# A change to a kernel

A Trainium2 kernel in raw Bass. Each change is traced through the code before it is run; then its result is given, and at the end why.

## The inputs

From the reference program:

~~~python
kernel_name = 'mk_sandwich_d1_jaxref_r8_1efdc5'
~~~

The reference program's inputs, by name, type and shape:

~~~text
L0_attn_in_sequence_bwc: float32 [2, 2048, 128]
L0_attn_projection_1nck: float32 [1, 16, 128, 8]
L0_attn_halves: float32 [16, 28]
L0_attn_diagonals_nk: float32 [16, 8]
L0_attn_mixer_w: float32 [128, 128]
L0_attn_mixer_b: float32 [128]
L0_ffn_gate_w: float32 [8, 128]
L0_ffn_beta: float32 [8]
L0_ffn_gate_proj_w: float32 [8, 128, 256]
L0_ffn_up_proj_w: float32 [8, 128, 256]
L0_ffn_down_proj_w: float32 [8, 256, 128]
L0_ffn_shared_gate_w: float32 [1, 128, 256]
L0_ffn_shared_up_w: float32 [1, 128, 256]
L0_ffn_shared_down_w: float32 [1, 256, 128]
~~~

## The kernel

This version passes the check below. Parts that the changes do not touch are left out, as marked.

~~~python
from contextlib import ExitStack
import concourse.bass as bass
from concourse import mybir
F32 = mybir.dt.float32
F32R = mybir.dt.float32r
BF16 = mybir.dt.bfloat16
I32 = mybir.dt.int32
U32 = mybir.dt.uint32
ALU = mybir.AluOpType
ACT = mybir.ActivationFunctionType
AX = mybir.AxisListType
P = 128
G = 4
EPS = 1e-5
TOPK = 2
def build_sandwich(nc, x, proj, halves, diag, mixer_w, mixer_b, gate_w, beta,
                   wg, wu, wd, sg, su, sd, out):
    B, W, C = x.shape
    H, K = diag.shape
    E, _, M = wg.shape
    MC = M // P
    TPB = W // P
    TILES = B * TPB
    QS = TPB // G
    STEPS = B * QS
    T = B * W
    assert C == P and H * K == P and B == 2 and TOPK * M == 4 * P
    REGION = T + P
    ROW = P + 4
    EMPTY_REGION = E * REGION
    UNROLL = 12
    SLOTS = -(-((TOPK * T + E * (P - 1)) // P) // UNROLL) * UNROLL
    NOWHERE = TOPK * T
    x_v = x.rearrange("b (p j) c -> p b j c", p=P)
    out_v = out.rearrange("b (p j) c -> p b j c", p=P)
    with ExitStack() as ctx:
        def sb(name, shape, dt=F32):
            return ctx.enter_context(nc.sbuf_tensor(name, shape, dt))
        def sem(name):
            return ctx.enter_context(nc.semaphore(name))
        rows_d = nc.dram_tensor("expert_rows", [EMPTY_REGION + P, ROW], F32).ap()
        res_d = nc.dram_tensor("expert_results", [TOPK * T, C], F32).ap()
        res_v = res_d.rearrange("(k p t) c -> p k t c", k=TOPK, p=P)
        X = sb("X", [P, B, TPB, C])
        xnT = sb("xnT", [P, B, TPB * P])
        x1 = sb("x1", [P, B, TPB, C])
        ysh = sb("ysh", [P, B, TPB, C])
        ids = sb("ids", [P, TOPK, B, TPB], I32)
# ... lines 49 to 51 left out
        down = sb("down", [P, E + 1, MC, C])
        ident = sb("ident", [P, P])
        headmask = sb("headmask", [P, H, K])
        below = sb("below", [P, P], BF16)
        ones_b = sb("ones_b", [P, P], BF16)
        iota8 = sb("iota8", [P, E])
        centre = sb("centre", [P, P])
        ones_row = sb("ones_row", [1, P])
        iota_t = sb("iota_t", [1, SLOTS])
# ... lines 61 to 67 stand in the diff
        mix = sb("mix", [P, C])
        mixT = sb("mixT", [P, C])
        mixb = sb("mixb", [P, 1])
        mixb_c = sb("mixb_c", [P, 1])
        ucomp = sb("ucomp", [P, K])
        dcomp = sb("dcomp", [P, 1])
        ubig = sb("ubig", [P, P])
        udiag = sb("udiag", [P, P])
        iddiag = sb("iddiag", [P, P])
        metric = sb("metric", [P, P])
        LT = sb("LT", [P, P])
        gw = sb("gw", [E, C])
        gwT = sb("gwT", [P, E])
        gw_hi = sb("gw_hi", [P, 2, E], F32R)
        gw_lo = sb("gw_lo", [P, 2, E], F32R)
        beta_sb = sb("beta_sb", [1, E])
        beta_row = sb("beta_row", [1, G, 2, E])
        S_sb = [sb(f"S_sb{b}", [P, P]) for b in range(B)]
        T1 = [sb(f"T1_{b}", [P, P]) for b in range(B)]
        Gm = [sb(f"Gm{b}", [P, P]) for b in range(B)]
        R_sb = [sb(f"R_sb{b}", [P, P]) for b in range(B)]
        A_sb = [sb(f"A_sb{b}", [P, P]) for b in range(B)]
        xn = [sb(f"xn{u}", [P, G, C]) for u in range(2)]
        st = [sb(f"st{u}", [P, G, 6]) for u in range(2)]
        mv = [sb(f"mv{u}", [P, G, 2]) for u in range(2)]
# ... lines 93 to 106 left out
        src = [sb(f"src{u}", [P, TOPK, G, ROW]) for u in range(2)]
# ... lines 108 to 112 left out
        mask = sb("mask", [P, G + 1, E], BF16)
# ... lines 114 to 116 left out
        carry = sb("carry", [P, E])
# ... lines 118 to 125 left out
        past = sb("past", [1, SLOTS, E])
        past_s = sb("past_s", [1, SLOTS, E])
        exp_f = sb("exp_f", [1, SLOTS])
        exp_i = sb("exp_i", [1, SLOTS], I32)
        row_f = sb("row_f", [1, SLOTS])
        row_g = sb("row_g", [1, SLOTS])
        row_i = sb("row_i", [1, SLOTS], I32)
        rowt = [sb(f"rowt{v}", [P, ROW]) for v in range(UNROLL)]
# ... lines 134 to 139 left out
        first_y = X
        second_y = xnT[:].rearrange("p b (t c) -> p b t c", c=C)
        bank = [ctx.enter_context(nc.psum_tensor(f"bank{i}", [P, 512], F32)) for i in range(8)]
        xnT_ps = bank[0:2]
        S_ps = bank[2:4]
        prep_ps = bank[4]
        chain_ps = [bank[5 + b][:, 0:P] for b in range(B)]
        LT_ps = bank[7][:, 0:P]
        outT_ps, attn_ps, xtT_ps, small_ps = bank[0], bank[1], bank[2], bank[3]
# ... lines 149 to 160 stand in the diff
        gu_in = sem("gu_in")
        down_in = sem("down_in")
        zeroed = sem("zeroed")
        consts = sem("consts")
        pool_chain = sem("pool_chain")
        prep_mm = sem("prep_mm")
        prep_sb = sem("prep_sb")
        metric_ready = sem("metric_ready")
        gw_lo_done = sem("gw_lo_done")
        beta_ready = sem("beta_ready")
# ... lines 171 to 208 left out
        empty_out = sem("empty_out")
# ... lines 210 to 214 left out
        silu_done = sem("silu_done")
        hid_done = sem("hid_done")
        hidT_tr = sem("hidT_tr")
        hidT_done = sem("hidT_done")
        y_mm = sem("y_mm")
        ysh_done = sem("ysh_done")
        eo_done = sem("eo_done")
        row_in = [sem(f"row_in{v}") for v in range(UNROLL)]
        rowT_tr = sem("rowT_tr")
# ... lines 224 to 230 stand in the diff
        mv4_done = sem("mv4_done")
        ln4_c = sem("ln4_c")
        fo_done = sem("fo_done")
        sum_done = sem("sum_done")
        out_sent = sem("out_sent")
        block = ctx.enter_context(nc.Block())
        def after(eng, s, value):
            if not isinstance(value, int) or value > 0:
                eng.wait_ge(s, value)
# ... lines 240 to 243 left out
        def back(q, u, d):
            v = (u - d) % 2
            return q - (d - u + v) // 2, v
        def num(q, u):
            return q * 2 + u
        def exists(q):
            return not isinstance(q, int) or 0 <= q < QS
        def steps(eng, body):
            for u in range(2):
                body(0, u)
            with eng.Fori(1, QS) as q:
                for u in range(2):
                    body(q, u)
        def steps_lagged(eng, body, lag):
# ... lines 258 to 262 left out
            for n in range(2 * QS - 1, 2 * QS + lag):
                body(n // 2, n % 2)
        def slots(eng, body, lag):
            for v in range(UNROLL):
                body(0, v)
            with eng.Fori(1, SLOTS // UNROLL - 1) as j:
                for v in range(UNROLL):
                    body(j, v)
            for v in range(UNROLL):
                body(SLOTS // UNROLL - 1, v)
            for v in range(lag):
                body(SLOTS // UNROLL, v)
        def stored(j, v):
            return j * (16 * UNROLL // 4) + (v // 4) * 16 + 16
        def unit_at(j, v):
            return j + v // UNROLL, v % UNROLL
        def tiles(t, q, u):
            return t[:, u, bass.ds(q * G, G)]
        def bc(ap, axis, shape):
            return ap.unsqueeze(axis).to_broadcast(shape)
        @block.sync
        def _(sp):
# ... lines 285 to 291 stand in the diff
            sp.dma_start(gu_f[:, 0:E, M:2 * M], wu.rearrange("e h m -> h e m")).then_inc(gu_in, 16)
            sp.dma_start(down[:, E, :, :], sd[0].rearrange("(a p) h -> p a h", p=P)).then_inc(down_in, 16)
            for e in range(E):
                sp.dma_start(down[:, e, :, :],
                             wd[e].rearrange("(a p) h -> p a h", p=P)).then_inc(down_in, 16)
            sp.wait_ge(pad_ready, 1)
            for e in range(E):
                row = sp.value_load(pad_row[0:1, e:e + 1], min_val=e * REGION, max_val=e * REGION + T)
                sp.dma_start(rows_d[bass.ds(row, P), :], empty_row[:]).then_inc(pads_out, 16)
            sp.wait_ge(tables, 1)
            for u in range(2):
                sp.wait_ge(rows_out[u], 16 * G * TOPK * QS)
            sp.wait_ge(empty_out, 16)
            sp.wait_ge(pads_out, 16 * E)
            first_row = [sp.alloc_register(f"first_row{v}") for v in range(UNROLL)]
            def load(j, v):
                after(sp, res_out[v % 4], stored(j - 1, v) if not isinstance(j, int) or j > 0 else 0)
                row = sp.snap(first_row[v], min_val=0, max_val=EMPTY_REGION)
                sp.dma_start(rowt[v][:, :], rows_d[bass.ds(row, P), :]).then_inc(row_in[v], 16)
            def loads(j):
                sp.reg_load(first_row, row_i[0:1, bass.ds(j * UNROLL, UNROLL)])
                for v in range(UNROLL):
                    load(j, v)
            loads(0)
            with sp.Fori(1, SLOTS // UNROLL) as j:
                loads(j)
            for v in range(4):
                sp.wait_ge(res_out[v], 16 * SLOTS // 4)
            for q in range(QS):
# ... lines 321 to 327 stand in the diff
            steps(sp, output)
            sp.wait_ge(out_sent, 16 * STEPS)
        @block.gpsimd
        def _(gp):
            done = [0]
            def link(ins):
# ... lines 334 to 373 stand in the diff
                nc.gpsimd.tensor_tensor(rstd_u[:], vpe_u[:], mhalf[:], ALU.pow).then_inc(s, 1)
            def norm_shift(mv_u, vpe_u, rstd_u, nmean_u, shift_u, s, base):
                nc.gpsimd.tensor_scalar(nmean_u[:], mv_u[:, :, 0], -1.0, None, ALU.mult).then_inc(s, 1)
                norm(mv_u[:, :, 1], 1.0, vpe_u, rstd_u, s, base + 1)
                gp.wait_ge(s, base + 3)
                nc.gpsimd.tensor_tensor(shift_u[:], nmean_u[:], rstd_u[:], ALU.mult).then_inc(s, 1)
            def ln1(q, u):
                after(gp, xn_done, num(q, u) - 1)
# ... lines 382 to 397 stand in the diff
                        rows_d, bass.IndirectOffsetOnAxis(ap=slot[u][:, i, k:k + 1], axis=0),
                        src[u][:, k, i, :], None).then_inc(rows_out[u], 16)
            def attn_step(q, u):
                q1, u1 = back(q, u, 1)
                q2, u2 = back(q, u, 2)
                q3, u3 = back(q, u, 3)
                if exists(q1):
                    wait_apart(gp, mv3_done, num(q1, u1) + 1)
                    norm(mv3[u1][:, :, 1], 1.0, vpe3[u1], rstd3[u1], ln3_c, num(q1, u1) * 2)
                if exists(q3):
                    scatter(q3, u3, 2)
                    scatter(q3, u3, 3)
                if exists(q):
                    wait_apart(gp, sumsq_done, num(q, u) + 1)
                    norm(sumsq[u][:], 1.0 / P, vpe[u], rstd[u], ln2_c, num(q, u) * 2)
                if exists(q2):
                    wait_apart(gp, src_x_done, num(q2, u2) + 1)
                    wait_apart(gp, src_done, num(q2, u2) + 1)
                    scatter(q2, u2, 0)
                    scatter(q2, u2, 1)
            steps_lagged(gp, attn_step, 3)
            def store(j, v):
                wait_apart(gp, eo_done, j * UNROLL + v + 1)
                nc.gpsimd.indirect_dma_start(
                    res_d, bass.IndirectOffsetOnAxis(ap=rowt[v][:, P:P + 1].bitcast(U32), axis=0),
                    eo[v % 4][:], None, bounds_check=TOPK * T - 1, oob_is_err=False
                ).then_inc(res_out[v % 4], 16)
            slots(gp, store, 0)
            def last(q, u):
                after(gp, fo_done, num(q, u) - 1)
                wait_apart(gp, mv4_done, num(q, u) + 1)
                norm_shift(mv[u], vpe[u], rstd[u], nmean[u], shift[u], ln4_c, num(q, u) * 4)
            steps(gp, last)
        def silu(act, g, v):
            act.wait_ge(gu_mm, g + 1)
            after(act, hid_done, g - 1)
            nc.scalar.activation(sgate[v][:], gu_ps[v][:, 0:M], ACT.Silu).then_inc(silu_done, 1)
        def hidT_copy(act, g, v, own=False):
# ... lines 436 to 438 left out
            after(act, y_mm, g - 1)
            nc.scalar.activation(hidT[v][:].rearrange("p a t -> p (a t)"), hidT_ps[own][v],
                                 ACT.Copy).then_inc(hidT_done, 1)
        @block.scalar
        def _(act):
            act.dma_start(Wc[:], proj[0].rearrange("n c k -> c n k")).then_inc(attn_w_in, 16)
            act.dma_start(mix[:], mixer_w).then_inc(attn_w_in, 16)
            act.dma_start(mixb[:], mixer_b.rearrange("(c a) -> c a", a=1), allow_slow_non_contiguous=True).then_inc(attn_w_in, 16)
# ... lines 447 to 458 stand in the diff
                for i in range(G):
                    last = nc.scalar.activation(xn[u][:, i, :], X[:, u, bass.ds(q * G + i, 1), :].rearrange("p a c -> p (a c)"),
# ... lines 461 to 477 stand in the diff
                    act.wait_ge(chain_mm, n * B + b + 1)
                    nc.scalar.activation(dst[b][:], chain_ps[b], ACT.Copy).then_inc(chain_sb, 1)
            def high(e):
                nc.scalar.activation(gu_hi[:, e, :], gu_f[:, e, :], ACT.Copy).then_inc(gu_hi_done, 1)
            act.wait_ge(gu_in, 64)
            high(E)
            def unit(q, u, i):
                g = num(q, u) * G + i
# ... lines 486 to 488 left out
            def ysh_copy(q, u, i):
                if i < 0:
                    q, u = back(q, u, 1)
                    i += G
                    if not exists(q):
# ... lines 494 to 496 left out
                nc.scalar.activation(ysh[:, u, bass.ds(q * G + i, 1), :].rearrange("p a c -> p (a c)"),
                                     y_ps[False][i % 2], ACT.Copy).then_inc(ysh_done, 1)
            def attention_T(q, u):
# ... lines 500 to 502 left out
                nc.scalar.activation(outT[u][:], outT_ps[:, :], ACT.Identity, bias=mixb_c[:]).then_inc(outT_sb, 1)
            def attn_step(q, u):
                q1, u1 = back(q, u, 1)
                q2, u2 = back(q, u, 2)
# ... lines 507 to 510 left out
                if exists(q2):
                    unit(q2, u2, 1)
                    after(act, rows_out[u2], q2 * 16 * G * TOPK)
                    for k in range(TOPK):
                        last = nc.scalar.activation(src[u2][:, k, :, 0:P], xt[u2][:], ACT.Copy)
                    last.then_inc(src_x_done, 1)
                if exists(q):
                    act.wait_ge(attn_tr, s + 1)
                    after(act, x1_done, s - 1)
                    for i in range(G):
                        last = nc.scalar.activation(tln[u][:, i, :], attn_ps[:, i * P:(i + 1) * P], ACT.Square,
                                                    accum_out=sumsq[u][:, i:i + 1])
                    last.then_inc(sumsq_done, 1)
                if exists(q2):
                    unit(q2, u2, 2)
                if exists(q1):
                    act.wait_ge(xtT_tr, s1 + 1)
                    after(act, gu_mm, (s1 - 1) * G)
                    nc.scalar.activation(xh[u1][:].rearrange("p i t -> p (i t)"), xtT_ps[:, :],
                                         ACT.Copy).then_inc(xh_done, 1)
                if exists(q2):
                    unit(q2, u2, 3)
                if exists(q):
                    act.wait_ge(ln2_c, s * 2 + 2)
                    for i in range(G):
                        last = nc.scalar.activation(tln[u][:, i, :], attn_ps[:, i * P:(i + 1) * P], ACT.Copy,
                                                    scale=rstd[u][:, i:i + 1])
                    last.then_inc(tln_done, 1)
                if exists(q1):
                    act.wait_ge(logits_mm, s1 + 1)
                    after(act, rb_c, s1 * RB)
                    nc.scalar.activation(th[:], lg_ps[:, :, 0, :], ACT.Tanh, scale=0.5).then_inc(th_done, 1)
                    unit(q1, u1, 0)
            steps_lagged(act, attn_step, 2)
            hidT_copy(act, TILES - 1, 1)
            ysh_copy(QS - 1, 1, 2)
            ysh_copy(QS - 1, 1, 3)
            for e in range(E):
                high(e)
            def row_high(j, v):
                r = j * UNROLL + v
                act.wait_ge(rowT_tr, r + 1)
                after(act, gu_mm, r - 4 + TILES + 1)
                nc.scalar.activation(rh[v % 4][:], rowT_ps[v % 2][:, 0:P], ACT.Copy).then_inc(rh_done, 1)
            def routed(j, v):
                r = j * UNROLL + v
                if not isinstance(r, int) or r < SLOTS:
                    silu(act, r + TILES, v % 2)
                if not isinstance(r, int) or r + 2 < SLOTS:
                    row_high(*unit_at(j, v + 2))
                if not isinstance(r, int) or 1 <= r <= SLOTS:
                    hidT_copy(act, r - 1 + TILES, (v - 1) % 2, True)
# ... lines 563 to 579 stand in the diff
                last.then_inc(st_sem, 1)
                wait_apart(dve, st_sem, s + 1)
                for i in range(G):
                    last = nc.vector.bn_aggr(mv_u[:, i, :], st_u[:, i, :])
                last.then_inc(mv_sem, 1)
            def xnT_copy(q, u):
                s = num(q, u)
                dve.wait_ge(gram_tr, s + 1)
# ... lines 588 to 607 stand in the diff
            def low(n, e):
                dve.wait_ge(gu_hi_done, n + 1)
                nc.vector.tensor_tensor(gu_lo[:, e, :], gu_f[:, e, :], gu_hi[:, e, :].bitcast(F32),
                                        ALU.subtract).then_inc(gu_lo_done, 1)
            low(0, E)
            def hidden(g, v):
                dve.wait_ge(silu_done, g + 1)
                after(dve, hidT_tr, g - 1)
                nc.vector.tensor_tensor(hid[v][:], sgate[v][:], gu_ps[v][:, M:2 * M], ALU.mult).then_inc(hid_done, 1)
            def normalise(q, u):
                s = num(q, u)
                dve.wait_ge(ln3_c, s * 2 + 2)
                after(dve, src_x_done, s - 1)
                for i in range(G):
                    last = nc.vector.tensor_scalar(xt[u][:, i, :], x1[:, u, bass.ds(q * G + i, 1), :].rearrange("p a c -> p (a c)"),
                                                   mv3[u][:, i, 0:1], rstd3[u][:, i:i + 1], ALU.subtract, ALU.mult)
                last.then_inc(xt_done, 1)
            def low_part(q, u):
                dve.wait_ge(xh_done, num(q, u) + 1)
                nc.vector.tensor_tensor(xl[u][:].rearrange("p i t -> p (i t)"), xtT_ps[:, :],
                                        xh[u][:].rearrange("p i t -> p (i t)").bitcast(F32),
                                        ALU.subtract).then_inc(xl_done, 1)
            def choose(q, u):
                s = num(q, u)
                n = [0]
                def link(ins):
                    n[0] += 1
                    ins.then_inc(r1_c, 1)
                    wait_apart(dve, r1_c, s * R1 + n[0])
                wait_apart(dve, th_done, s + 1)
                for i in range(G):
                    last = nc.vector.max(mx[:, i, :], lg_ps[:, i, 1, :])
                link(last)
                for i in range(G):
                    last = nc.vector.max_index(ix[:, i, :], mx[:, i, :], lg_ps[:, i, 1, :])
# ... lines 643 to 647 left out
                nc.vector.tensor_tensor(mask[:, 0:G, :], chosen[:, :, 0, :], chosen[:, :, 1, :],
                                        ALU.add).then_inc(mask_done, 1)
            def probabilities(q, u):
                s = num(q, u)
                nc.vector.tensor_tensor(picked[:], chosen[:], bc(th[:], 2, [P, G, TOPK, E]),
                                        ALU.mult).then_inc(rb_c, 1)
                dve.wait_ge(rb_c, s * RB + 1)
                nc.vector.tensor_reduce(weight[:], picked[:], axis=AX.X, op=ALU.add).then_inc(rb_c, 1)
            def places(q, u):
                s = num(q, u)
                dve.wait_ge(prefix_mm, s + 1)
                nc.vector.tensor_tensor(place[:], pre_ps[:, 0:G, :], bc(carry[:], 1, [P, G, E]),
                                        ALU.add).then_inc(r2_c, 1)
# ... lines 661 to 665 left out
                nc.vector.tensor_tensor(picked[:], chosen[:], bc(place[:], 2, [P, G, TOPK, E]),
                                        ALU.mult).then_inc(r2_c, 1)
# ... lines 668 to 670 left out
                nc.vector.tensor_tensor(carry[:], carry[:], pre_ps[:, G, :], ALU.add).then_inc(r2_c, 1)
                with nc.allow_low_precision(reason="whole numbers below 2 ** 24"):
                    nc.vector.tensor_reduce(slot[u][:], picked[:], axis=AX.X, op=ALU.add).then_inc(src_done, 1)
                dve.wait_ge(r2_c, s * R2 + R2)
            def attn_step(q, u):
                q1, u1 = back(q, u, 1)
                q2, u2 = back(q, u, 2)
# ... lines 678 to 688 left out
                if exists(q):
                    s = num(q, u)
                    dve.wait_ge(tln_done, s + 1)
                    nc.vector.tensor_tensor(tiles(x1, q, u), tln[u][:], tiles(X, q, u), ALU.add).then_inc(x1_done, 1)
# ... lines 693 to 700 left out
            def link(ins):
                n[0] += 1
                ins.then_inc(tab_c, 1)
                dve.wait_ge(tab_c, n[0])
            nc.vector.tensor_copy(pad_row[:], carry[0:1, :]).then_inc(pad_ready, 1)
# ... lines 706 to 717 left out
            link(nc.vector.tensor_reduce(row_f[:], past_s[:], axis=AX.X, op=ALU.add))
            link(nc.vector.scalar_tensor_tensor(out=row_g[:], in0=iota_t[:], scalar=float(P), in1=row_f[:],
                                                op0=ALU.mult, op1=ALU.add))
            nc.vector.tensor_scalar(row_i[:], row_g[:], float(EMPTY_REGION), None, ALU.min).then_inc(tables, 1)
            for e in range(E):
                low(e + 1, e)
            def row_low(j, v):
                dve.wait_ge(rh_done, j * UNROLL + v + 1)
                nc.vector.tensor_tensor(rl[v % 4][:], rowT_ps[v % 2][:, 0:P], rh[v % 4][:].bitcast(F32),
                                        ALU.subtract).then_inc(rl_done, 1)
            def routed(j, v):
                r = j * UNROLL + v
                if not isinstance(r, int) or r < SLOTS:
                    hidden(r + TILES, v % 2)
                if not isinstance(r, int) or r + 2 < SLOTS:
                    row_low(*unit_at(j, v + 2))
                if not isinstance(r, int) or r >= 2:
                    jw, w = unit_at(j, v - 2)
                    dve.wait_ge(y_mm, r - 2 + TILES + 1)
                    if not isinstance(r, int) or r >= 6:
                        dve.wait_ge(res_out[w % 4], stored(*unit_at(j, v - 6)))
                    nc.vector.tensor_scalar(eo[w % 4][:], y_ps[True][w % 2], rowt[w][:, P + 1:P + 2], None,
                                            ALU.mult).then_inc(eo_done, 1)
# ... lines 741 to 768 stand in the diff
                after(pe, xnT_done, s - 1)
                for i in range(G):
                    mm(S_ps[u][:, 0:P], xn[u][:, i, :], xn[u][:, i, :], start=isinstance(q, int) and i == 0,
                       stop=i == G - 1, skip_group_check=True)
                for i in range(G):
# ... lines 774 to 790 stand in the diff
                                        (Gm, mixT, gm_done, 0), (LT, R_sb, chain_sb, 2 * B)):
                for b in range(B):
                    pe.wait_ge(ready, at + b + 1)
                    left = Wf if lhs is None else lhs[:] if lhs is LT else lhs[b][:]
                    right = Wf if rhs is None else rhs[:] if rhs is mixT else rhs[b][:]
                    mm(chain_ps[b], left, right, start=True, stop=True).then_inc(chain_mm, 1)
            pe.wait_ge(chain_sb, 4 * B)
            pe.wait_ge(xnT_done, STEPS)
            def gate_up(g, v, hi, lo, e):
                after(pe, hid_done, g - 1)
                mm(gu_ps[v][:, :], hi, gu_hi[:, e, :], start=True, stop=False)
                mm(gu_ps[v][:, :], hi, gu_lo[:, e, :], start=False, stop=False)
                mm(gu_ps[v][:, :], lo, gu_hi[:, e, :], start=False, stop=True).then_inc(gu_mm, 1)
            def hidden_T(g, v, own=False):
# ... lines 805 to 807 left out
                after(pe, hidT_done, g - 1 if own else g)
                for a in range(MC):
                    last = nc.tensor.transpose(hidT_ps[own][v][:, a * P:(a + 1) * P], hid[v][:, a * P:(a + 1) * P], ident[:])
                last.then_inc(hidT_tr, 1)
            def result(g, v, e, own=False):
                pe.wait_ge(hidT_done, g + 1)
                for a in range(MC):
                    last = mm(y_ps[own][v], hidT[v][:, a, :], down[:, e, a, :], start=a == 0, stop=a == MC - 1)
                last.then_inc(y_mm, 1)
# ... lines 817 to 828 left out
            def attention(q, u):
# ... lines 830 to 832 left out
                for i in range(G):
                    last = nc.tensor.transpose(attn_ps[:, i * P:(i + 1) * P], outT[u][:, i * P:(i + 1) * P], ident[:])
                last.then_inc(attn_tr, 1)
            def attn_step(q, u):
                q1, u1 = back(q, u, 1)
                q2, u2 = back(q, u, 2)
# ... lines 839 to 841 left out
                if exists(q2):
                    shared(q2, u2, 1)
                    pe.wait_ge(mask_done, num(q2, u2) + 1)
                    mm(pre_ps, below[:], mask[:], start=True, stop=False)
                    for i in range(G):
                        last = mm(pre_ps[:, i + 1:G + 1, :], ones_b[:], bc(mask[:, i, :], 1, [P, G - i, E]),
                                  start=False, stop=i == G - 1)
                    last.then_inc(prefix_mm, 1)
# ... lines 850 to 853 left out
                if exists(q1):
                    pe.wait_ge(xt_done, s1 + 1)
                    after(pe, xl_done, s1)
                    for i in range(G):
                        last = nc.tensor.transpose(xtT_ps[:, i * P:(i + 1) * P], xt[u1][:, i, :], ident[:])
                    last.then_inc(xtT_tr, 1)
                if exists(q2):
                    shared(q2, u2, 3)
                if exists(q1):
                    if isinstance(s1, int) and s1 == 0:
                        pe.wait_ge(gw_lo_done, 1)
                        pe.wait_ge(beta_ready, 1)
# ... lines 866 to 871 left out
                    for i in range(G):
                        for x_part, w_part in ((xh, gw_hi), (xh, gw_lo), (xl, gw_hi), (xl, gw_lo)):
                            last = mm(lg_ps[:, i].rearrange("p w e -> p (w e)"), x_part[u1][:, i, :],
                                      w_part[:].rearrange("p w e -> p (w e)"), start=False,
                                      stop=w_part is gw_lo and x_part is xl, skip_group_check=True)
                    last.then_inc(logits_mm, 1)
# ... lines 878 to 880 left out
            pe.wait_ge(ysh_done, TILES - 2)
            result(TILES - 2, 0, E)
            pe.wait_ge(ysh_done, TILES - 1)
            result(TILES - 1, 1, E)
            pe.wait_ge(ysh_done, TILES)
            pe.wait_ge(tables, 1)
            pe.wait_ge(gu_lo_done, E + 1)
            def row_T(j, v):
                pe.wait_ge(row_in[v], j * 16 + 16)
                after(pe, rl_done, j * UNROLL + v - 1)
                nc.tensor.transpose(rowT_ps[v % 2][:, 0:P], rowt[v][:, 0:P], ident[:]).then_inc(rowT_tr, 1)
# ... lines 892 to 900 left out
            def routed(j, v):
                r = j * UNROLL + v
                if not isinstance(r, int) or r < SLOTS:
                    e = expert(v)
                    pe.wait_ge(rl_done, r + 1)
                    gate_up(r + TILES, v % 2, rh[v % 4][:], rl[v % 4][:], e)
                if not isinstance(r, int) or r + 2 < SLOTS:
                    row_T(*unit_at(j, v + 2))
                if v == 4 and (not isinstance(j, int) or j + 1 < SLOTS // UNROLL):
                    pe.reg_load(coming, exp_i[0:1, bass.ds((j + 1) * UNROLL, UNROLL)])
                if not isinstance(r, int) or 1 <= r <= SLOTS:
                    hidden_T(r - 1 + TILES, (v - 1) % 2, True)
                if not isinstance(r, int) or r >= 2:
                    e = expert(v - 2)
                    after(pe, eo_done, r - 3)
                    result(r - 2 + TILES, v % 2, e, True)
# ... lines 917 to 919 left out
                    routed(j, v)
            row_T(0, 0)
            row_T(0, 1)
            for k in range(2):
                pe.reg_mov(own[UNROLL + k], 0)
            pe.reg_load(coming, exp_i[0:1, 0:UNROLL])
            block_of(0, UNROLL)
            with pe.Fori(1, SLOTS // UNROLL - 1) as j:
                block_of(j, UNROLL)
# ... lines 929 to 942 stand in the diff
        "L0_ffn_shared_down_w"]
def kernel(**inputs):
    import numpy as np
    import concourse.bacc as bacc
    from concourse.bass_utils import run_bass_kernel_spmd
    nc = bacc.Bacc("TRN2", target_bir_lowering=False, num_devices=1)
    arrays, args = {}, []
    for name in _INS:
# ... lines 951 to 958 left out
~~~

## The check

Each version is built for the chip and then run in the instruction-level simulator with its race detector on. The run must end, and the outputs must be finite and agree with the reference within bounds. A version can fail by a data race, a semaphore race, a deadlock, NaN or inf, wrong values, a read of memory that it has not written, or a refusal by the build. The simulator fills memory that was never written with NaN and refuses most reads of bytes that still belong to an earlier tile.

## Change 1, to the kernel above

~~~diff
--- before.py
+++ after.py
@@ -61,7 +61,7 @@
         upto = sb("upto", [1, E, E])
         regbase = sb("regbase", [P, E])
         mhalf = sb("mhalf", [P, G])
-        pidx = sb("pidx", [P, 1])
+        table_in = sb("table_in", [P, G])
         empty_row = sb("empty_row", [P, ROW])
         Wc = sb("Wc", [P, H, K])
         WT = sb("WT", [P, P])
@@ -149,12 +149,12 @@
         lg_ps = small_ps[:, 0:G * 2 * E].rearrange("p (i w e) -> p i w e", i=G, w=2)
         pre_ps = small_ps[:, 128:128 + (G + 1) * E].rearrange("p (i e) -> p i e", i=G + 1)
         rowT_ps = bank[0:2]
-        z_ps = bank[0:2]
+        z_ps = bank[0:4]
         gu_ps = bank[4:6]
         hidT_ps = {False: [bank[6][:, 0:M]] * 2, True: [bank[6][:, 0:M], bank[2][:, 0:M]]}
         y_ps = {False: [bank[7][:, 0:C]] * 2, True: [bank[7][:, 0:C], bank[3][:, 0:C]]}
         waits_apart = sem("waits_apart")
-        x_in = [sem(f"x_in{q}") for q in range(QS)]
+        x_in = [sem(f"x_in{n}") for n in range(STEPS)]
         attn_w_in = sem("attn_w_in")
         metric_in = sem("metric_in")
         router_w_in = sem("router_w_in")
@@ -224,7 +224,7 @@
         rh_done = sem("rh_done")
         rl_done = sem("rl_done")
         res_out = [sem(f"res_out{v}") for v in range(4)]
-        y_in = [sem(f"y_in{q}") for q in range(QS)]
+        y_in = [sem(f"y_in{n}") for n in range(STEPS)]
         z0_done = sem("z0_done")
         z_mm = sem("z_mm")
         st4_w = sem("st4_w")
@@ -285,7 +285,14 @@
             for q in range(QS):
                 for u in range(B):
                     sp.dma_start(X[:, u, q * G:(q + 1) * G, :],
-                                 x_v[:, u, q * G:(q + 1) * G, :]).then_inc(x_in[q], 16)
+                                 x_v[:, u, q * G:(q + 1) * G, :]).then_inc(x_in[num(q, u)], 16)
+            sp.wait_ge(zeroed, 1)
+            sp.dma_start(dcomp[:], diag.rearrange("h (k a) -> (h k) a", a=1), allow_slow_non_contiguous=True).then_inc(metric_in, 16)
+            off = 0
+            for k in range(K - 1):
+                sp.dma_start(ucomp[k:P:K, k + 1:K], halves[:, off:off + K - 1 - k],
+                             allow_slow_non_contiguous=True).then_inc(metric_in, 16)
+                off += K - 1 - k
             sp.dma_start(gu_f[:, E, 0:M], sg[0]).then_inc(gu_in, 16)
             sp.dma_start(gu_f[:, E, M:2 * M], su[0]).then_inc(gu_in, 16)
             sp.dma_start(gu_f[:, 0:E, 0:M], wg.rearrange("e h m -> h e m")).then_inc(gu_in, 16)
@@ -321,7 +328,7 @@
                 for u in range(2):
                     for k, y in enumerate((first_y, second_y)):
                         sp.dma_start(tiles(y, q, u),
-                                     res_v[:, k, u * TPB + q * G:u * TPB + (q + 1) * G, :]).then_inc(y_in[q], 16)
+                                     res_v[:, k, u * TPB + q * G:u * TPB + (q + 1) * G, :]).then_inc(y_in[num(q, u)], 16)
             def output(q, u):
                 sp.wait_ge(sum_done, num(q, u) + 1)
                 sp.dma_start(tiles(out_v, q, u), tiles(first_y, q, u)).then_inc(out_sent, 16)
@@ -334,40 +341,52 @@
                 done[0] += 1
                 ins.then_inc(pool_chain, 1)
                 gp.wait_ge(pool_chain, done[0])
+            nc.gpsimd.memset(mhalf[:], -0.5)
             nc.gpsimd.memset(ucomp[:], 0.0).then_inc(zeroed, 1)
-            nc.gpsimd.memset(mhalf[:], -0.5)
             link(nc.gpsimd.memset(ident[:], 0.0))
             link(nc.gpsimd.affine_select(out=ident[:], in_=ident[:], compare_op=ALU.not_equal, fill=1.0,
                                          base=0, pattern=[[-1, P]], channel_multiplier=1))
-            nc.gpsimd.tensor_scalar(centre[:], ident[:], 1.0 / P, None, ALU.subtract)
-            nc.gpsimd.memset(ones_row[:], 1.0)
-            nc.gpsimd.memset(beta_row[:], 0.0)
-            link(nc.gpsimd.memset(headmask[:], 1.0))
-            link(nc.gpsimd.affine_select(out=headmask[:], in_=headmask[:], compare_op=ALU.is_ge, fill=0.0,
-                                         base=0, pattern=[[-K, H], [0, K]], channel_multiplier=1))
-            link(nc.gpsimd.affine_select(out=headmask[:], in_=headmask[:], compare_op=ALU.is_ge, fill=0.0,
-                                         base=K - 1, pattern=[[K, H], [0, K]], channel_multiplier=-1))
-            nc.gpsimd.memset(ones_b[:], 1.0)
-            link(nc.gpsimd.memset(below[:], 1.0))
-            link(nc.gpsimd.affine_select(out=below[:], in_=below[:], compare_op=ALU.is_gt, fill=0.0,
-                                         base=0, pattern=[[1, P]], channel_multiplier=-1))
-            nc.gpsimd.memset(mask[:], 0.0)
-            nc.gpsimd.iota(iota8[:], pattern=[[1, E]], base=0, channel_multiplier=0, allow_small_or_imprecise_dtypes=True)
-            nc.gpsimd.iota(regbase[:], pattern=[[REGION, E]], base=0, channel_multiplier=0, allow_small_or_imprecise_dtypes=True)
-            nc.gpsimd.iota(carry[:], pattern=[[REGION, E]], base=0, channel_multiplier=0, allow_small_or_imprecise_dtypes=True)
-            nc.gpsimd.iota(pidx[:], pattern=[[0, 1]], base=0, channel_multiplier=1, allow_small_or_imprecise_dtypes=True)
-            nc.gpsimd.iota(iota_t[:], pattern=[[1, SLOTS]], base=0, channel_multiplier=0, allow_small_or_imprecise_dtypes=True)
-            nc.gpsimd.iota(ids[:], pattern=[[T, TOPK], [TPB, B], [1, TPB]], base=0,
-                           channel_multiplier=TILES)
-            for u in range(2):
-                nc.gpsimd.memset(src[u][:], 0.0)
-            link(nc.gpsimd.memset(upto[:], 1.0))
-            link(nc.gpsimd.affine_select(out=upto[:], in_=upto[:], compare_op=ALU.is_ge, fill=0.0,
-                                         base=0, pattern=[[1, E], [-1, E]], channel_multiplier=0))
-            link(nc.gpsimd.memset(empty_row[:], 0.0))
-            link(nc.gpsimd.memset(empty_row[:, P:P + 1].bitcast(I32), NOWHERE))
-            nc.gpsimd.dma_start(rows_d[EMPTY_REGION:EMPTY_REGION + P, :], empty_row[:]).then_inc(empty_out, 16)
-            gp.engine_nop().then_inc(consts, 1)
+            nc.gpsimd.tensor_scalar(centre[:], ident[:], 1.0 / P, None, ALU.subtract).then_inc(consts, 1)
+            def more_constants():
+                link(nc.gpsimd.memset(headmask[:], 1.0))
+                link(nc.gpsimd.affine_select(out=headmask[:], in_=headmask[:], compare_op=ALU.is_ge, fill=0.0,
+                                             base=0, pattern=[[-K, H], [0, K]], channel_multiplier=1))
+                link(nc.gpsimd.affine_select(out=headmask[:], in_=headmask[:], compare_op=ALU.is_ge, fill=0.0,
+                                             base=K - 1, pattern=[[K, H], [0, K]], channel_multiplier=-1))
+                metric_parts()
+                nc.gpsimd.memset(ones_row[:], 1.0)
+                nc.gpsimd.memset(beta_row[:, :, 0, :], 0.0)
+                nc.gpsimd.memset(ones_b[:], 1.0)
+                link(nc.gpsimd.memset(below[:], 1.0))
+                link(nc.gpsimd.affine_select(out=below[:], in_=below[:], compare_op=ALU.is_gt, fill=0.0,
+                                             base=0, pattern=[[1, P]], channel_multiplier=-1))
+                nc.gpsimd.memset(mask[:], 0.0)
+                nc.gpsimd.iota(iota8[:], pattern=[[1, E]], base=0, channel_multiplier=0, allow_small_or_imprecise_dtypes=True)
+                nc.gpsimd.iota(regbase[:], pattern=[[REGION, E]], base=0, channel_multiplier=0, allow_small_or_imprecise_dtypes=True)
+                nc.gpsimd.iota(carry[:], pattern=[[REGION, E]], base=0, channel_multiplier=0, allow_small_or_imprecise_dtypes=True)
+                nc.gpsimd.iota(iota_t[:], pattern=[[1, SLOTS]], base=0, channel_multiplier=0, allow_small_or_imprecise_dtypes=True)
+                nc.gpsimd.iota(ids[:], pattern=[[T, TOPK], [TPB, B], [1, TPB]], base=0,
+                               channel_multiplier=TILES)
+                for u in range(2):
+                    nc.gpsimd.memset(src[u][:, :, :, P:ROW], 0.0)
+                link(nc.gpsimd.memset(upto[:], 1.0))
+                link(nc.gpsimd.affine_select(out=upto[:], in_=upto[:], compare_op=ALU.is_ge, fill=0.0,
+                                             base=0, pattern=[[1, E], [-1, E]], channel_multiplier=0))
+                link(nc.gpsimd.memset(empty_row[:], 0.0))
+                link(nc.gpsimd.memset(empty_row[:, P:P + 1].bitcast(I32), NOWHERE))
+                nc.gpsimd.dma_start(rows_d[EMPTY_REGION:EMPTY_REGION + P, :], empty_row[:]).then_inc(empty_out, 16)
+                gp.wait_ge(router_w_in, 32)
+                nc.gpsimd.tensor_copy(beta_row[:, :, 1, :], bc(beta_sb[:], 1, [1, G, E])).then_inc(beta_ready, 1)
+                gp.wait_ge(prep_sb, 2)
+                nc.gpsimd.tensor_tensor(gw_lo[:], bc(gwT[:], 1, [P, 2, E]), gw_hi[:].bitcast(F32),
+                                        ALU.subtract).then_inc(gw_lo_done, 1)
+                gp.engine_nop().then_inc(consts, 1)
+            def metric_parts():
+                gp.wait_ge(metric_in, 16 * K)
+                nc.gpsimd.tensor_tensor(ubig[:].rearrange("p (h k) -> p h k", h=H),
+                                        bc(ucomp[:], 1, [P, H, K]), headmask[:], ALU.mult)
+                link(nc.gpsimd.tensor_scalar(iddiag[:], ident[:], dcomp[:], None, ALU.mult))
+                nc.gpsimd.tensor_tensor(udiag[:], ubig[:], iddiag[:], ALU.add).then_inc(metric_ready, 1)
             def norm(var, factor, vpe_u, rstd_u, s, base):
                 nc.gpsimd.tensor_scalar(vpe_u[:], var, factor, EPS, ALU.mult, ALU.add).then_inc(s, 1)
                 gp.wait_ge(s, base + 1)
@@ -382,16 +401,7 @@
                 wait_apart(gp, mv1_done, num(q, u) + 1)
                 norm_shift(mv[u], vpe[u], rstd[u], nmean[u], shift[u], ln1_c, num(q, u) * 4)
             steps(gp, ln1)
-            gp.wait_ge(metric_in, 16 * K)
-            nc.gpsimd.tensor_tensor(ubig[:].rearrange("p (h k) -> p h k", h=H),
-                                    bc(ucomp[:], 1, [P, H, K]), headmask[:], ALU.mult)
-            link(nc.gpsimd.tensor_scalar(iddiag[:], ident[:], dcomp[:], None, ALU.mult))
-            nc.gpsimd.tensor_tensor(udiag[:], ubig[:], iddiag[:], ALU.add).then_inc(metric_ready, 1)
-            gp.wait_ge(router_w_in, 32)
-            nc.gpsimd.tensor_copy(beta_row[:, :, 1, :], bc(beta_sb[:], 1, [1, G, E])).then_inc(beta_ready, 1)
-            gp.wait_ge(prep_sb, 2)
-            nc.gpsimd.tensor_tensor(gw_lo[:], bc(gwT[:], 1, [P, 2, E]), gw_hi[:].bitcast(F32),
-                                    ALU.subtract).then_inc(gw_lo_done, 1)
+            more_constants()
             def scatter(q, u, i):
                 for k in range(TOPK):
                     nc.gpsimd.indirect_dma_start(
@@ -447,12 +457,14 @@
             act.dma_start(gw[:], gate_w).then_inc(router_w_in, 16)
             act.dma_start(beta_sb[:], beta.rearrange("(a e) -> a e", a=1)).then_inc(router_w_in, 16)
             act.wait_ge(zeroed, 1)
-            act.dma_start(dcomp[:], diag.rearrange("h (k a) -> (h k) a", a=1), allow_slow_non_contiguous=True).then_inc(metric_in, 16)
-            off = 0
-            for k in range(K - 1):
-                act.dma_start(ucomp[k:P:K, k + 1:K], halves[:, off:off + K - 1 - k],
-                              allow_slow_non_contiguous=True).then_inc(metric_in, 16)
-                off += K - 1 - k
+            nc.scalar.activation(table_in[:], mhalf[:], ACT.Silu)
+            act.wait_ge(prep_mm, 1)
+            nc.scalar.activation(WT[:], prep_ps[:, 0:128], ACT.Copy)
+            nc.scalar.activation(mixT[:], prep_ps[:, 128:256], ACT.Copy)
+            nc.scalar.activation(mixb_c[:], prep_ps[:, 256 + E:257 + E], ACT.Copy)
+            nc.scalar.activation(gwT[:], prep_ps[:, 256:256 + E], ACT.Copy).then_inc(prep_sb, 1)
+            act.wait_ge(prep_sb, 1)
+            nc.scalar.activation(gw_hi[:], bc(gwT[:], 1, [P, 2, E]), ACT.Copy).then_inc(prep_sb, 1)
             def first(q, u):
                 act.wait_ge(ln1_c, num(q, u) * 4 + 4)
                 after(act, gram_tr, num(q, u) - 1)
@@ -461,17 +473,10 @@
                                                 ACT.Identity, bias=shift[u][:, i:i + 1], scale=rstd[u][:, i:i + 1])
                 last.then_inc(xn_done, 1)
             steps(act, first)
-            act.wait_ge(prep_mm, 1)
-            nc.scalar.activation(WT[:], prep_ps[:, 0:128], ACT.Copy)
-            nc.scalar.activation(mixT[:], prep_ps[:, 128:256], ACT.Copy)
-            nc.scalar.activation(mixb_c[:], prep_ps[:, 256 + E:257 + E], ACT.Copy)
-            nc.scalar.activation(gwT[:], prep_ps[:, 256:256 + E], ACT.Copy).then_inc(prep_sb, 1)
-            act.wait_ge(prep_sb, 1)
-            nc.scalar.activation(gw_hi[:], bc(gwT[:], 1, [P, 2, E]), ACT.Copy).then_inc(prep_sb, 1)
             act.wait_ge(gram_tr, STEPS)
             for b in range(B):
                 nc.scalar.activation(S_sb[b][:], S_ps[b][:, 0:P], ACT.Copy).then_inc(chain_sb, 1)
-            act.wait_ge(prep_mm, 2)
+            act.wait_ge(prep_mm, 3)
             nc.scalar.activation(LT[:], LT_ps, ACT.Copy).then_inc(prep_sb, 1)
             for n, dst in ((0, T1), (2, R_sb), (3, A_sb)):
                 for b in range(B):
@@ -563,17 +568,15 @@
             row_high(0, 0)
             row_high(0, 1)
             slots(act, routed, 1)
-            def last_step(q, u):
-                s = num(q, u)
-                act.wait_ge(ln4_c, s * 4 + 4)
+            for n in range(STEPS):
+                q, u = n // 2, n % 2
+                act.wait_ge(ln4_c, n * 4 + 4)
                 for i in range(G):
-                    last = nc.scalar.activation(first_y[:, u, bass.ds(q * G + i, 1), :].rearrange("p a c -> p (a c)"), z_ps[u][:, i * P:(i + 1) * P], ACT.Identity,
+                    last = nc.scalar.activation(first_y[:, u, q * G + i, :], z_ps[n % 4][:, i * P:(i + 1) * P], ACT.Identity,
                                                 bias=shift[u][:, i:i + 1], scale=rstd[u][:, i:i + 1])
                 last.then_inc(fo_done, 1)
-            steps(act, last_step)
         @block.vector
         def _(dve):
-            dve.wait_ge(consts, 1)
             def stats(src_of, st_u, mv_u, st_sem, mv_sem, s):
                 for i in range(G):
                     last = nc.vector.bn_stats(st_u[:, i, :], src_of(i))
@@ -588,20 +591,18 @@
                 nc.vector.tensor_copy(xnT[:, u, bass.ds(q * G * P, G * P)], xnT_ps[u][:, :]).then_inc(xnT_done, 1)
             def make_metric():
                 dve.wait_ge(metric_ready, 1)
-                dve.wait_ge(prep_sb, 1)
+                dve.wait_ge(prep_mm, 2)
                 nc.vector.tensor_tensor(metric[:], prep_ps[:, 384:512], udiag[:], ALU.add).then_inc(metric_ready, 1)
-            for q in range(QS):
-                dve.wait_ge(x_in[q], 32)
-                for u in range(2):
-                    s = num(q, u)
+            for s in range(STEPS + 3):
+                if s < STEPS:
+                    q, u = s // 2, s % 2
+                    dve.wait_ge(x_in[s], 16)
                     after(dve, ln1_c, (s - 1) * 4)
                     stats(lambda i: X[:, u, q * G + i, :], st[u], mv[u], st1_w, mv1_done, s)
-                if q >= 1:
-                    for u in range(2):
-                        xnT_copy(q - 1, u)
-            for u in range(2):
-                xnT_copy(QS - 1, u)
+                if s >= 3:
+                    xnT_copy((s - 3) // 2, (s - 3) % 2)
             make_metric()
+            dve.wait_ge(consts, 2)
             for b in range(B):
                 dve.wait_ge(chain_mm, B + b + 1)
                 nc.vector.tensor_tensor(Gm[b][:], chain_ps[b], headmask[:].rearrange("p h k -> p (h k)"), ALU.mult).then_inc(gm_done, 1)
@@ -741,28 +742,33 @@
             row_low(0, 0)
             row_low(0, 1)
             slots(dve, routed, 2)
-            def last_step(q, u):
-                q1, u1 = back(q, u, 1)
-                q2, u2 = back(q, u, 2)
-                if exists(q):
-                    dve.wait_ge(y_in[q], 16 * 2 * TOPK)
+            for n in range(STEPS + 4):
+                if n < STEPS:
+                    q, u = n // 2, n % 2
+                    dve.wait_ge(y_in[n], 16 * TOPK)
                     nc.vector.tensor_tensor(tiles(first_y, q, u), tiles(first_y, q, u), tiles(second_y, q, u),
                                             ALU.add).then_inc(z0_done, 1)
-                if exists(q1):
-                    s = num(q1, u1)
+                if 2 <= n < STEPS + 2:
+                    s = n - 2
                     wait_apart(dve, z_mm, s + 1)
                     after(dve, ln4_c, (s - 1) * 4)
-                    stats(lambda i: z_ps[u1][:, i * P:(i + 1) * P], st[u1], mv[u1], st4_w, mv4_done, s)
-                if exists(q2):
-                    dve.wait_ge(fo_done, num(q2, u2) + 1)
-                    nc.vector.tensor_tensor(tiles(first_y, q2, u2), tiles(first_y, q2, u2), tiles(x1, q2, u2),
+                    stats(lambda i: z_ps[s % 4][:, i * P:(i + 1) * P], st[s % 2], mv[s % 2], st4_w, mv4_done, s)
+                if n >= 4:
+                    q, u = (n - 4) // 2, n % 2
+                    dve.wait_ge(fo_done, n - 3)
+                    nc.vector.tensor_tensor(tiles(first_y, q, u), tiles(first_y, q, u), tiles(x1, q, u),
                                             ALU.add).then_inc(sum_done, 1)
-            for n in range(STEPS + 2):
-                last_step(n // 2, n % 2)
         @block.tensor
         def _(pe):
             mm = nc.tensor.matmul
+            Wf = Wc[:].rearrange("p h k -> p (h k)")
             pe.wait_ge(consts, 1)
+            pe.wait_ge(attn_w_in, 48)
+            pe.wait_ge(router_w_in, 32)
+            nc.tensor.transpose(prep_ps[:, 0:128], Wf, ident[:])
+            mm(prep_ps[:, 128:256], mix[:], centre[:], start=True, stop=True)
+            nc.tensor.transpose(prep_ps[:, 256:256 + E], gw[:], ident[0:E, 0:E])
+            mm(prep_ps[:, 256 + E:257 + E], centre[:], mixb[:], start=True, stop=True).then_inc(prep_mm, 1)
             def first(q, u):
                 s = num(q, u)
                 pe.wait_ge(xn_done, s + 1)
@@ -774,17 +780,10 @@
                     last = nc.tensor.transpose(xnT_ps[u][:, i * P:(i + 1) * P], xn[u][:, i, :], ident[:])
                 last.then_inc(gram_tr, 1)
             steps(pe, first)
-            Wf = Wc[:].rearrange("p h k -> p (h k)")
-            pe.wait_ge(attn_w_in, 48)
-            pe.wait_ge(router_w_in, 32)
             pe.wait_ge(metric_ready, 1)
-            nc.tensor.transpose(prep_ps[:, 0:128], Wf, ident[:])
-            mm(prep_ps[:, 128:256], mix[:], centre[:], start=True, stop=True)
-            nc.tensor.transpose(prep_ps[:, 256:256 + E], gw[:], ident[0:E, 0:E])
-            mm(prep_ps[:, 256 + E:257 + E], centre[:], mixb[:], start=True, stop=True)
+            pe.wait_ge(prep_sb, 1)
             nc.tensor.transpose(prep_ps[:, 384:512], ubig[:], ident[:]).then_inc(prep_mm, 1)
             pe.wait_ge(metric_ready, 2)
-            pe.wait_ge(prep_sb, 1)
             mm(LT_ps, metric[:], WT[:], start=True, stop=True).then_inc(prep_mm, 1)
             pe.wait_ge(prep_sb, 3)
             for lhs, rhs, ready, at in ((S_sb, None, chain_sb, 0), (None, T1, chain_sb, B),
@@ -929,14 +928,14 @@
             block_of(SLOTS // UNROLL - 1, UNROLL)
             routed(SLOTS // UNROLL - 1, UNROLL)
             routed(SLOTS // UNROLL - 1, UNROLL + 1)
-            def last_step(q, u):
-                s = num(q, u)
-                pe.wait_ge(z0_done, s + 1)
-                after(pe, fo_done, s - 1)
-                mm(z_ps[u][:, :], ident[:], tiles(first_y, q, u).rearrange("p i c -> p (i c)"), start=True, stop=False)
-                mm(z_ps[u][:, :], ident[:], tiles(ysh, q, u).rearrange("p i c -> p (i c)"), start=False,
-                   stop=True).then_inc(z_mm, 1)
-            steps(pe, last_step)
+            for n in range(STEPS):
+                q, u = n // 2, n % 2
+                pe.wait_ge(z0_done, n + 1)
+                after(pe, fo_done, n - 3)
+                for y, first_part in ((first_y, True), (ysh, False)):
+                    last = mm(z_ps[n % 4][:, :], ident[:], tiles(y, q, u).rearrange("p i c -> p (i c)"),
+                              start=first_part, stop=not first_part)
+                last.then_inc(z_mm, 1)
 _INS = ["L0_attn_in_sequence_bwc", "L0_attn_projection_1nck", "L0_attn_halves", "L0_attn_diagonals_nk",
         "L0_attn_mixer_w", "L0_attn_mixer_b", "L0_ffn_gate_w", "L0_ffn_beta", "L0_ffn_gate_proj_w",
         "L0_ffn_up_proj_w", "L0_ffn_down_proj_w", "L0_ffn_shared_gate_w", "L0_ffn_shared_up_w",
~~~

### Trace

1. Hunks in order.
- `pidx` goes, `table_in` [P, G] comes.
- `z_ps` grows from `bank[0:2]` to `bank[0:4]`.
- `x_in` and `y_in` become one semaphore per step.
- SP issues the `dcomp`/`ucomp` loads, after `zeroed`, instead of ACT.
- Pool: `mhalf` memset first; `consts` counted twice (after `centre`, at the end); other constants and metric parts move behind `ln1`; `beta_row` and `src` memsets narrowed.
- ACT: a Silu of `mhalf`; the `prep_ps` copies move before `first`; the last wait becomes `prep_mm` 3.
- DVE: no initial `consts` wait; statistics loop per step, `xnT_copy` lagging by 3; `consts` 2 before `Gm`.
- PE: four prep operations move before `first`, `prep_mm` gets three increments.
- Final layernorm is unrolled over n on ACT, DVE and PE, with four z banks.

2. Metric loads. SP issues one `dcomp` DMA and K-1 `ucomp` DMAs, 16 each, so `gp.wait_ge(metric_in, 16 * K)` needs all of them. The `ucomp` memset precedes through `sp.wait_ge(zeroed, 1)`. SP has only X loads in front, none waiting. The memset is Pool's second instruction, so no cycle starts here.

3. Is `mhalf` written before ACT reads it? `memset(mhalf[:], -0.5)` stands before `memset(ucomp[:], 0.0).then_inc(zeroed, 1)`, and ACT waits on `zeroed`. The Trainium skill says each GpSimd core finishes its share of one instruction before the next, and completion needs all eight; so the second memset's completion covers the first. Source and destination are both [P, G], and nothing printed reads `table_in`.

4. Does PE at `consts` 1 have its operands? It uses `ident` and `centre`. Both `ident` writes are linked, and `centre` itself carries the increment. `Wc`, `mix`, `mixb` come under `attn_w_in` 48 (three DMAs), `gw` under `router_w_in` 32. All four outputs are in bank 4; `prep_mm` becomes 1 on the last one.

5. Bank 4 hand-over. ACT waits `prep_mm` 1 and reads four column ranges; the `gwT` copy raises `prep_sb` to 1. PE writes columns 384:512 only after `pe.wait_ge(prep_sb, 1)`, so no ACT read overlaps it. ACT's next copy, `gw_hi`, reads SBUF `gwT` after its own wait. DVE reads 384:512 after `prep_mm` 2, which is the `ubig` transpose. LT makes it 3 and ACT waits for 3. `WT` precedes the `gwT` copy on ACT, so LT's operand is covered. `prep_sb` counts gwT 1, gw_hi 2, LT 3, which matches Pool's 2 and PE's 3.

6. Can this prologue hang? Pool runs `ln1` before `more_constants`. ACT's prep depends on PE's prep, which needs only `consts` 1 and DMAs, both ahead of `ln1`. So ACT reaches `first`. Later Pool's `wait_ge(prep_sb, 2)` is met by ACT work already ahead of `first`. PE waits `metric_ready` 1 after its `first` loop; Pool gives it from `metric_parts`, needing only `metric_in`. DVE then raises it to 2 after `prep_mm` 2. Acyclic.

7. DVE loop with lag 3. At s=0, 1, 2 only statistics run. At s=3: stats(3) waits `ln1_c` 8, that is Pool steps 0 and 1, and then `xnT_copy(0)` waits `gram_tr` 1. Pool(1) needs `xn_done` 0; PE first(0) needs ACT first(0), which needs Pool(0). Could the longer lag lock PE? PE first(s) waits `xnT_done` s-1, that is copy s-2, in DVE trip s+1. That trip's stats wait for Pool(s-1), which waits `xn_done` s-2, that is ACT first(s-3), needing `gram_tr` s-4 from PE first(s-5). All are older than s. The last trips, STEPS to STEPS+2, copy the remaining three. `st[u]` and `mv[u]` were last used by s-2, and `ln1_c` (s-1)*4 covers Pool through s-2.

8. Load semaphores: `x_in[num(q, u)]` gets one DMA, 16, and the wait is 16. `y_in[num(q, u)]` gets TOPK=2 DMAs, 32, and `16 * TOPK` is 32. Partial counts cannot pass either wait. The semaphore count grows by 2·QS; X, xnT, x1 and ysh each cost B·TPB·512 bytes per partition, which keeps QS small.

9. Which reads relied on DVE's removed initial wait? Before `consts` 2, DVE touches X, `st`, `mv`, `xnT_ps`, `xnT`, `prep_ps`, `udiag` and `metric`; none is a constant. `headmask`, `carry`, `iota8`, `iota_t`, `ids` come later. PE's `below` and `ones_b` stand behind `mask_done`, produced by DVE after `consts` 2. SP's `empty_row` read is behind `pad_ready`, again DVE. `ones_row` and both halves of `beta_row` precede the `beta_ready` increment on Pool, which PE awaits.

10. Does the narrowed `src` memset leave bytes unwritten? It covers P:ROW; ACT writes 0:P for both k over `xt` before `src_x_done`. `scatter` waits `src_x_done` and `src_done`. Full row covered. DVE's writers of the tail are in left-out lines, but all come after `consts` 2. `pidx` has no printed reader.

11. Four z banks against the routed phase. Banks 0 and 1 were `rowT_ps`, bank 2 `hidT_ps[True][1]`, bank 3 `y_ps[True][1]`. The first z matmul waits `z0_done` 1, from DVE after its whole routed loop. That loop's last `eo` read is of y, whose `y_mm` followed `hidT_done`, so ACT's bank 2 reads are complete. DVE's row reads are in its own earlier stream; ACT's fed `rh_done`. Nothing is left reading banks 0 to 3.

12. z reuse: n=4 returns to bank 0, and `after(pe, fo_done, 1)` means ACT finished step 0, itself after DVE's statistics through `ln4_c`. For general n, `fo_done` n-3 is step n-4. On one bank ACT follows DVE through `ln4_c` n*4+4.

13. Tail trips. n=0, 1: z0 only. n=2: z0(2), stats(0) waiting `z_mm` 1. n=4: z0(4), stats(2) waiting `ln4_c` 4 (Pool step 0), then sum(0) waiting `fo_done` 1. ACT step 0 needs Pool 0, needing stats(0) from trip 2. Last, n=STEPS+3: sum(STEPS-1) waits `fo_done` STEPS; its stats ran at n=STEPS+1. PE's `z_mm(s)` needs z0(s), two trips back, and `fo_done` s-3, older still. Pool's `shift[u]` overwrite waits `fo_done` num-1, so ACT's read of step num-2 is over. `n % 2` has the parity of n-4, so sum indices agree.

14. In-place `first_y`: ACT overwrites step n after `ln4_c`, hence after `z_mm`, so PE has read it. DVE adds `x1` after `fo_done`, SP stores after `sum_done`. `start` is true for `first_y` and false for `ysh`, both full-bank outputs of 512 columns.

15. Python names: `metric_parts` is defined after `more_constants` but before its call. The lambdas run inside `stats`, so rebinding is harmless. The rebinding of `n` on DVE comes after the table `link` calls. `Wf` is defined before use.

16. No fault stands. The riskiest new access is the z matmul into banks 2 and 3, formerly routed-phase banks; `pe.wait_ge(z0_done, n + 1)` closes it, since DVE reaches z0 only after every `y_mm`. The left-out helper `wait_apart` and unseen users of `pidx` remain the small doubt. The forecast is a pass.

Verdict before the run: it passes the check (chance of passing: 88 in 100).

### Result

The version passed the check.

## Why change 1 passed

A near version failed with a data race:

~~~text
RaceCondition: Single-core race (core 0)
WRITE(ucomp) without proper synchronization with prior op READ(ucomp) which is Activation instruction #6, but this WRITE is only synchronized with Activation instructions through #0. The current op is SDMA packets on HWDGE queue of SP (qSPDynamicHW) engines 0,1,2,3,4,5,6,7,8,9,10,11,12,13,14,15 (#9 on engine 0).
Prior Instruction I-1080 : ACT Activation wait:S[zeroed]>=1 out=[dt.float32@table_in_set:[[8, 128], [1, 8]]] in=[dt.float32@ucomp_set:[[8, 128], [1, 8]], 0, 1, 0] func=ActivationFunctionType.Silu 
[cut]
~~~

From that version to this one:

~~~diff
--- before.py
+++ after.py
@@ -62,5 +62,5 @@
         regbase = sb("regbase", [P, E])
         mhalf = sb("mhalf", [P, G])
-        table_in = sb("table_in", [P, K])
+        table_in = sb("table_in", [P, G])
         empty_row = sb("empty_row", [P, ROW])
         Wc = sb("Wc", [P, H, K])
@@ -342,6 +342,6 @@
                 ins.then_inc(pool_chain, 1)
                 gp.wait_ge(pool_chain, done[0])
+            nc.gpsimd.memset(mhalf[:], -0.5)
             nc.gpsimd.memset(ucomp[:], 0.0).then_inc(zeroed, 1)
-            nc.gpsimd.memset(mhalf[:], -0.5)
             link(nc.gpsimd.memset(ident[:], 0.0))
             link(nc.gpsimd.affine_select(out=ident[:], in_=ident[:], compare_op=ALU.not_equal, fill=1.0,
@@ -458,5 +458,5 @@
             act.dma_start(beta_sb[:], beta.rearrange("(a e) -> a e", a=1)).then_inc(router_w_in, 16)
             act.wait_ge(zeroed, 1)
-            nc.scalar.activation(table_in[:], ucomp[:], ACT.Silu)
+            nc.scalar.activation(table_in[:], mhalf[:], ACT.Silu)
             act.wait_ge(prep_mm, 1)
             nc.scalar.activation(WT[:], prep_ps[:, 0:128], ACT.Copy)
~~~

The place where the near version broke is the new Silu on ACT, released only by `act.wait_ge(zeroed, 1)`. SP waits for that same `zeroed` and then loads halves into `ucomp`, so neither engine orders the other.

The near version read `ucomp` in the Silu. Its message names that pair: the Activation reads `ucomp` after `wait:S[zeroed]>=1`, and an SDMA write on SP's queue is synchronised with Activation only through #0, while the read is #6. The rule, from the message, is that a write must be ordered after an earlier read of the same bytes. One shared producer does not do that.

Here `nc.scalar.activation(table_in[:], mhalf[:], ACT.Silu)` reads a buffer whose only printed write is `nc.gpsimd.memset(mhalf[:], -0.5)`. No printed DMA reloads it.

That memset now stands before the `ucomp` memset that raises `zeroed`. In the old order `zeroed` would not have covered it (not run). The skill page on GpSimd has a core start the next instruction after finishing its share of this one, and completion takes all eight; both memsets span all partitions. `table_in` takes `mhalf`'s [P, G] shape and nothing printed reads it.

On a chip. No chip run of this version is shown, and a pass in the simulator leaves that open.

The trace in hindsight. Step 3 decided it: the `mhalf` memset precedes the one carrying `zeroed`, so ACT's read is covered. Step 3 left unsaid that `mhalf` has no later writer, which is the half the near version's race turns on; the printed lines confirm it. Step 1 has one slip: it says the metric parts move behind `ln1`, but they already stood after `steps(gp, ln1)`; only the other constants moved there, and nothing later rests on this. The counts in steps 5, 7, 12 and 13 recount correctly.

Steps 9 and 10 rested partly on left-out DVE lines, and step 16 kept doubts about `wait_apart` and `pidx`. The pass shows that no race or build error arose from them in the simulator. Step 16 ranked the z matmul riskiest; the near run shows the Silu's operand was the tighter spot.

To carry over. When a dummy read is added behind a semaphore that also releases a DMA into the same buffer, check that the read is ordered before that write. If the operand is switched to another buffer, check that its write is covered by the semaphore and that nothing rewrites it.
